# A change to a kernel

A Trainium2 kernel in raw Bass. Each change is traced through the code before it is run; then its result is given, and at the end why.

## The inputs

From the reference program:

~~~python
kernel_name = 'mk_conv_preact_d4_conv_nchw32_r4_dac04b'
~~~

The reference program's inputs, by name, type and shape:

~~~text
x: float32 [16, 32, 64, 64]
L0_conv_weight: float32 [32, 32, 3, 3]
L0_conv_bias: float32 [32]
L1_conv_weight_ih: float32 [96, 96]
L1_conv_bias_ih: float32 [96]
L1_conv_weight_hh: float32 [96, 32]
L1_conv_bias_hh: float32 [96]
L2_conv_w_real: float32 [32, 32, 16, 16]
L2_conv_w_imag: float32 [32, 32, 16, 16]
L3_conv_kernel_re: float32 [32, 32, 64, 33]
L3_conv_kernel_im: float32 [32, 32, 64, 33]
L3_conv_bias: float32 [32, 1, 1]
~~~

## The kernel

This version passes the check below. Parts that the changes do not touch are left out, as marked.

~~~python
import numpy as np
import concourse.bass as bass
from concourse import mybir
from contextlib import ExitStack
F32 = mybir.dt.float32
ALU = mybir.AluOpType
ACT = mybir.ActivationFunctionType
B, C, H, W = 16, 32, 64, 64
HM = 4
H4 = H // HM
P = HM * C
ROWS = H4 * W
KW = W // 2
NYQ = W // 2 + 1
MODES = 16
GB = 4
NG = B // GB
TILE = 2 * HM * B
XT = 2 * B
CHUNK_T = 16
CHUNK = CHUNK_T * XT
NCHUNK = 2 * H * 4 // CHUNK_T
PLANES = 3 * HM * B
EPS = 1e-5
WARM_X, WARM_CONV_NORM, WARM_SCAN_END, WARM_OPERAND, WARM_SQUARES, WARM_NORM = 6, 8, 8, 16, 8, 16
# ... lines 26 to 40 left out
    scale = np.where(kw == 0, 0.5, 2.0)[:, None] / (H * W)
# ... lines 42 to 45 left out
    parts = dict(ident=ident, fw=fw.reshape(P, -1), fh=fh.reshape(P, -1), ih=ih, iw=iw)
    return group.astype(np.float32), {k: v.astype(np.float32) for k, v in parts.items()}
KEPT_COLS = dict(ident=P, ih=P, iw=2 * W)
FORWARD_COLS = dict(fw=4 * NYQ, fh=2 * H)
def program(nc, x, conv_w, conv_b, scan_wi, scan_wh, scan_b, w2, w3, w9, out_b, group_d, const_d, out):
    ctx = ExitStack()
    with ctx:
        def sem(name):
            return ctx.enter_context(nc.semaphore(name))
        def sb(name, cols):
            return ctx.enter_context(nc.sbuf_tensor(name, [P, cols], F32))
        image = sb("image", B * ROWS)
        spec = sb("spec", 2 * H * 4 * XT)
# ... lines 59 to 63 left out
        conv_m = matrices[:, nf:nf + 5 * P]
# ... lines 65 to 67 left out
        psum = ctx.enter_context(nc.psum_tensor("psum", [P, 8, 512], F32))
        cm = {}
        for buf, widths in ((kept, KEPT_COLS), (forward_m, FORWARD_COLS)):
# ... lines 71 to 75 left out
        def sm(n):
            at[0] += n
            return small[:, at[0] - n:at[0]]
# ... lines 79 to 90 left out
        var, rstd_in = sm(16), sm(16)
        sc0, sh0, sc1, sh1 = sm(GB), sm(GB), sm(GB), sm(GB)
        bias_c, bias_o, eps_c = sm(1), sm(1), sm(1)
        bias_s = sm(6)
        bias_rz = sm(2)
        PADW = W + 2
        padded = [spec[:, i * H4 * PADW:(i + 1) * H4 * PADW] for i in range(2)]
        edges = [spec[:, (2 + i) * H4 * PADW:(3 + i) * H4 * PADW] for i in range(2)]
        HB = B * H4 // 2
        off = 4 * H4 * PADW
        def scan_buf():
            nonlocal off
            off += HB
            return spec[:, off - HB:off]
# ... lines 105 to 125 left out
        conv_w_in, scan_w_in, group_in, const_in = map(sem, ("conv_w_in", "scan_w_in", "group_in", "const_in"))
# ... lines 127 to 129 left out
        conv_zeroed, scan_zeroed, pads_zeroed, eps_set = map(sem, ("conv_zeroed", "scan_zeroed", "pads_zeroed", "eps_set"))
        table_in = sem("table_in")
        half0, half1 = sem("half0"), sem("half1")
        carried = sem("carried")
        stat0, stat1 = sem("stat0"), sem("stat1")
        sum0, sum1 = sem("sum0"), sem("sum1")
        dev0, dev1 = sem("dev0"), sem("dev1")
        padded_ready, edges_ready = sem("padded_ready"), sem("edges_ready")
        conv_done, conv_added = sem("conv_done"), sem("conv_added")
        columns_ready, last_columns = sem("columns_ready"), sem("last_columns")
        bias_ready = sem("bias_ready")
        state_ready = [sem(f"state_ready{h}") for h in range(2)]
        sedge_ready = [sem(f"sedge_ready{h}") for h in range(2)]
        r_sum, z_sum, n_sum = [[sem(f"{g}_sum{h}") for h in range(2)] for g in "rzn"]
# ... lines 144 to 169 left out
        def steps_mean(n):
            return 1 + n + 2
        def steps_var(n):
            return steps_mean(n) + 3
        def steps_all(n):
            return steps_var(n) + 2
        KGN = steps_all(GB)
        EXTRA0 = steps_all(1) + steps_all(GB - 1) - KGN
        HALF_ADDED = 4 + 15 - 4
        L2_ADDED = 3 + 2 * HALF_ADDED
        STAT3 = 10
        ENERGY = 8.0 / (H * W) ** 2
        ds = bass.ds
        def images(j, n=GB):
            return image[:, ds(j * (GB * ROWS), n * ROWS)]
        def to_cols(op, j, u, cols, *func, **kw_):
            dst = columns.rearrange("p (w b h) -> p w b h", b=B, h=H4)[:, cols, ds(j * GB + u, 1), :] \
                .rearrange("p w o h -> p (o h) w")
            src = image[:, ds(j * (GB * ROWS) + u * ROWS, ROWS)].rearrange("p (h w) -> p h w", w=W)[:, :, cols]
            return op(dst, src, *func, **kw_)
        def to_stage(copy, j, q, *func, rows_=slice(0, H4)):
            src = images(j)[:, q * 2 * ROWS:(q + 1) * 2 * ROWS].rearrange("p (b h w) -> p b h w", b=2, w=W)
            dst = stage[:, q * 2 * ROWS:(q + 1) * 2 * ROWS].rearrange("p (h b w) -> p b h w", b=2, w=W)
            return copy(dst[:, :, rows_], src[:, :, rows_], *func)
        def to_by_h(copy, k, q, ri, *func):
            banks, chans = (2, 3) if k < 5 else (1, 2)
            at_ = (2 * k + 4) % 8
            src = psum[H * q:H * q + H, at_:at_ + banks, 0:4 * NYQ * chans] \
                .rearrange("p n (c r m) -> p n c r m", c=chans, r=2)[:, :, :, ri]
            dst = by_h[H * ri:H * ri + H, :].rearrange("p (q m c) -> p q m c", q=2, c=C)[:, q, :, 6 * k:6 * k + banks * chans] \
                .rearrange("p m (n c) -> p n c m", n=banks)
            return copy(dst, src, *func)
        def to_spectrum(copy, j, n, *func):
            if n < 8:
                g, t = n // 4, n % 4
                src = psum[:, n, :].rearrange("p (b r k) -> p b r k", b=GB, r=2)
                dst = spec[:, :].rearrange("p (g k t r b) -> p g t b r k", g=2, k=H, t=4, r=2)
                dst = dst[:, g, t, ds(j * GB, GB)]
            else:
                src = psum[:, 0, 0:2 * 16 * GB].rearrange("p (b r k) -> p b r k", b=GB, r=2)
                dst = spec9.rearrange("p (k r b) -> p b r k", k=16, r=2)[:, ds(j * GB, GB)]
            return copy(dst, src, *func)
        def positive(multiply, slot, m, columns_):
            src = columns_[C * m:C * m + C, :].rearrange("p (t r b) -> p t r b", r=2, b=B)
            dst = diag[slot][C * m:C * m + C, :].rearrange("p (t k q b) -> p t k q b", k=3, q=4, b=B)[:, :, 1:3, m, :]
            scale = rstd[C * m:C * m + C, :].unsqueeze(1).unsqueeze(1).broadcast_to([C, CHUNK_T, 2, B])
            return multiply(dst, src, scale, ALU.mult)
        def negative(activation, slot, m):
            d = diag[slot][C * m:C * m + C, :].rearrange("p (t k q b) -> p t k q b", k=3, q=HM, b=B)
            return activation(d[:, :, 0, m, :], d[:, :, 2, m, :], ACT.Copy, scale=-1.0)
        def chunk(c):
            return spec[:, ds(c * CHUNK, CHUNK)]
        def low_result(t, m, half):
            return psum[C * t:C * t + C, 2 * half:2 * half + 2, :] \
                .rearrange("p n (k r q b) -> p (n k) r q b", k=4, r=2, q=4)[:, :, :, m, :]
        def low_copy(m, half):
            return l2_copy[C * m:C * m + C, half * CHUNK // 2:(half + 1) * CHUNK // 2] \
                .rearrange("p (k r b) -> p k r b", r=2, b=B)
        def add_low(add, t, m, half):
            res = low_copy(m, half) if t == 3 else low_result(t, m, half)
            low = spec[C * m:C * m + C, 2 * half * CHUNK:2 * (half + 1) * CHUNK] \
                .rearrange("p (k t r b) -> p k t r b", t=4, r=2, b=B)[:, :, t]
            return add(low, low, res, ALU.add)
        ON_POOL = [(3, m) for m in range(HM)]
        BY_ACT, BY_DVE = (0, 1, 3, 4, 6, 7), (2, 5)
        T_ORDER = (4, 6, 0, 2, 5, 7, 1, 3)
        def to_kw(copy, k, x_, ri, *func):
            src = psum[H * x_:H * x_ + H, 2 * k:2 * k + 2, :].rearrange("p n (o r h) -> p (n o) r h", o=4, r=2)[:, :, ri]
            dst = by_kw[H * ri:H * ri + H, :].rearrange("p (x h o) -> p x o h", x=2, o=C)[:, x_, 8 * k:8 * k + 8]
            return copy(dst, src, *func)
        block = ctx.enter_context(nc.Block())
        @block.sync
        def _(sp):
            for u in range(GB):
                sp.dma_start(image[:, u * ROWS:(u + 1) * ROWS], x[:, u * ROWS:(u + 1) * ROWS]).then_inc(x_first[u], 16)
            sp.wait_ge(conv_w_in, 16 * 8)
            for j in range(1, NG):
                sp.dma_start(images(j), x[:, j * GB * ROWS:(j + 1) * GB * ROWS]).then_inc(x_in[j], 16)
            sp.wait_ge(scan_zeroed, 1)
            sv = scan_m[:, :].rearrange("p (k m) -> p k m", m=P)
            for hi in range(HM):
                lo, up = max(0, hi - 1), min(HM, hi + 2)
                sp.dma_start(sv[C * hi:C * hi + C, 0:3, C * lo:C * up],
                             scan_wi[:, :, C * (lo - hi + 1):C * (up - hi + 1)]).then_inc(scan_w_in, 16)
                sp.dma_start(sv[C * hi:C * hi + C, 6:9, C * hi:C * hi + C], scan_wh).then_inc(scan_w_in, 16)
            sp.dma_start(sv[0:C, 3:6, 0:C], scan_wi[:, :, 2 * C:3 * C]).then_inc(scan_w_in, 16)
            sp.dma_start(sv[C:2 * C, 3:6, P - C:P], scan_wi[:, :, 0:C]).then_inc(scan_w_in, 16)
            sp.dma_start(kept[:, :], const_d[:, 0:sum(KEPT_COLS.values())]).then_inc(const_in, 16)
            sp.dma_start(forward_m, const_d[:, sum(KEPT_COLS.values()):]).then_inc(const_in, 16)
            sp.wait_ge(state_ready[0], W)
            sp.wait_ge(state_ready[1], W)
            sp.dma_start(w2_m, w2).then_inc(w2_in, 16)
            for i in range(4):
                sp.wait_ge(l2_done, i + 1)
                sp.dma_start(w3_m[i], w3[:, i * 1024:(i + 1) * 1024]).then_inc(w3_in[i], 16)
            sp.wait_ge(mix_done, 1)
            sp.dma_start(w3_m[0], w9).then_inc(w3_in[0], 16)
            with sp.Fori(1, NCHUNK // 4) as q:
                for i in range(4):
                    sp.wait_ge(mix_done, q * 4 + (i - 2))
                    slot = (i + 1) % 4
                    sp.dma_start(w3_m[slot], w3[:, ds(q * 4096 + i * 1024, 1024)]).then_inc(w3_in[slot], 16)
            with sp.Fori(0, NG - 1) as j:
                sp.wait_ge(image_done, j * 16 + 16)
                sp.dma_start(out[:, ds(j * (GB * ROWS), GB * ROWS)], images(j)).then_inc(stored, 16)
            last = (NG - 1) * GB * ROWS
            for i in range(4):
                sp.wait_ge(image_done, (NG - 1) * 16 + 4 * (i + 1))
                band = [t[:, last:last + GB * ROWS].rearrange("p (b i m) -> p b i m", b=GB, i=4)[:, :, i] for t in (out, image)]
                sp.dma_start(band[0], band[1]).then_inc(stored, 16)
            sp.wait_ge(stored, 16 * (NG + 3))
        @block.gpsimd
        def _(pool):
# ... lines 283 to 285 left out
                pool.dma_start(bias_c[q, :], conv_b).then_inc(conv_b_in, 16)
            for hm in range(HM):
                q = slice(C * hm, C * hm + C)
                pool.dma_start(bias_o[q, :], out_b).then_inc(small_in, 16)
                pool.dma_start(bias_s[q, :], scan_b).then_inc(small_in, 16)
            nc.gpsimd.memset(scan_m[:, :], 0.0).then_inc(scan_zeroed, 1)
            with pool.Fori(0, W) as w:
                for h in range(2):
                    pool.wait_ge(state_ready[h], w + 1)
                    col = image[:, h * (B // 2 * ROWS):(h + 1) * (B // 2 * ROWS)] \
                        .rearrange("p (n w) -> p n w", w=W)[:, :, ds(w, 1)]
                    nc.gpsimd.tensor_tensor(col, col, state[h].unsqueeze(2), ALU.add).then_inc(added[h], 1)
            pool.wait_ge(t_done, 8)
            to_stage(nc.gpsimd.tensor_copy, 1, 0).then_inc(staged[0], 1)
            with pool.Fori(2, NG) as j:
                pool.wait_ge(t_done, j * 8)
                for q in range(2):
                    to_stage(nc.gpsimd.tensor_copy, j, q).then_inc(staged[q], 1)
            pool.wait_ge(w_done, 6 * NG)
            for i in range(2):
                nc.gpsimd.memset(diag[i], 0.0).then_inc(diag_zeroed, 1)
            pool.wait_ge(diag_zeroed, 2)
            pool.wait_ge(h_act, 6 * NG)
            pool.wait_ge(h_dve, 3 * NG)
            pool.wait_ge(stat2, B + 8)
            for c in range(4):
                if c >= 2:
                    pool.wait_ge(l2_done, c - 1)
                positive(nc.gpsimd.tensor_tensor, c % 2, 3, chunk(c)).then_inc(l2_pool, 1)
            for half in range(2):
                pool.wait_ge(l2_moved, HM * (half + 1))
                pool.wait_ge(sq_done, 2 * half + 3)
                for i, (t, m) in enumerate(ON_POOL):
                    pool.wait_ge(*((l2_pool_added, half * HM + i) if i or half else (l2_pool, 4)))
                    add_low(nc.gpsimd.tensor_tensor, t, m, half).then_inc(l2_pool_added, 1)
            pool.wait_ge(l2_pool_added, HM * 2)
            nc.gpsimd.memset(diag[2], 0.0).then_inc(diag_zeroed, 1)
            pool.wait_ge(sq_summed, 4)
            nc.gpsimd.memset(diag[3], 0.0).then_inc(diag_zeroed, 1)
# ... lines 325 to 344 left out
        def _(pe):
# ... lines 346 to 348 left out
            def keep_warm(n, data):
                for _ in range(n):
                    mm(psum[:, 4, 0:P], data, data, start=True, stop=True)
            def sum0_of(lo, n, need):
                pe.wait_ge(stat0, need)
                mm(psum[:, 7, 2 * lo:2 * (lo + n)], group_m[:, :], mv0[:, 2 * lo:2 * (lo + n)],
                   start=True, stop=True).then_inc(sum0, 1)
            def sum1_of(lo, n, need):
                pe.wait_ge(stat1, need)
                mm(psum[:, 6, 2 * lo:2 * (lo + n)], group_m[:, :], mv1[:, 2 * lo:2 * (lo + n)],
                   start=True, stop=True).then_inc(sum1, 1)
            def conv_group(j, first, last):
                for u in range(GB):
                    if u == 1 and not first:
                        sum1_of(0, GB, (j - 1) * KGN + steps_mean(GB))
                    if u == 3 and not last:
                        sum0_of(0, GB, (j + 1) * KGN + (EXTRA0 + steps_mean(GB)))
                    xn = padded[u % 2].rearrange("p (h w) -> p h w", w=PADW)
                    en = edges[u % 2].rearrange("p (h w) -> p h w", w=PADW)
                    pe.wait_ge(padded_ready, j * GB + (u + 1))
                    for half in range(2):
                        n = 2 * u + half
                        if not (first and n < 4):
                            pe.wait_ge(conv_added, j * 8 + (n - 3))
                        for kx in range(3):
                            mm(psum[:, n % 4, :], cv[:, kx, :], xn[:, 8 * half:8 * half + 8, kx:kx + W],
                               start=kx == 0, stop=False)
                    if first and u == 0:
                        sum0_of(1, GB - 1, steps_all(1) + steps_mean(GB - 1))
                    pe.wait_ge(edges_ready, j * (4 * GB) + 4 * (u + 1))
                    for half in range(2):
                        n = 2 * u + half
                        mm(psum[:, n % 4, :], cv[:, 3, :], en[:, 8 * half:8 * half + 8, 0:W],
                           start=False, stop=False)
                        mm(psum[:, n % 4, :], cv[:, 4, :], en[:, 8 * half:8 * half + 8, 2:2 + W],
                           start=False, stop=True).then_inc(conv_done, 1)
            pe.wait_ge(group_in, 16)
            sum0_of(0, 1, steps_mean(1))
            pe.wait_ge(pads_zeroed, 8)
            keep_warm(WARM_X, sedge[0])
            pe.wait_ge(conv_w_in, 16 * 8)
            conv_group(0, True, False)
            with pe.Fori(1, NG - 1) as j:
                conv_group(j, False, False)
            conv_group(NG - 1, False, True)
            sum1_of(0, GB - 1, (NG - 1) * KGN + steps_mean(GB - 1))
            keep_warm(WARM_CONV_NORM, group_m)
            sum1_of(GB - 1, 1, (NG - 1) * KGN + steps_all(GB - 1) + steps_mean(1))
            keep_warm(WARM_CONV_NORM, group_m)
            def from_column(h, w):
                for g, bank in ((0, 0), (1, 1), (2, 3)):
                    mm(psum[:, 4 * h + bank, 0:HB], sv[:, 6 + g, :], columns[:, ds(w * (2 * HB) + h * HB, HB)],
                       start=True, stop=bank == 3)
            def banks_free(h, w):
                pe.wait_ge(r_gate[h], w - 1)
                pe.wait_ge(z_gate[h], w - 1)
                pe.wait_ge(reset_done[h], w - 1)
            def from_state(h, w):
                pe.wait_ge(state_ready[h], w)
                for g in (0, 2, 1):
                    mm(psum[:, 4 * h + g, 0:HB], sv[:, g, :], state[h], start=g == 2, stop=False)
                pe.wait_ge(sedge_ready[h], w * 2)
                for g, s in ((0, r_sum), (2, n_sum), (1, z_sum)):
                    mm(psum[:, 4 * h + g, 0:HB], sv[:, 3 + g, :], sedge[h], start=False, stop=True).then_inc(s[h], 1)
            pe.wait_ge(scan_w_in, 16 * 10)
            pe.wait_ge(columns_ready, B // 2)
# ... lines 415 to 424 left out
            def scan_step(w):
                from_state(0, w)
                banks_free(1, w)
                from_column(1, w)
                from_state(1, w)
                banks_free(0, w + 1)
                from_column(0, w + 1)
# ... lines 432 to 510 left out
            def tiles(weights, planes, bank, done, starts=True):
                wt = weights.rearrange("p (t r o) -> p t r o", r=2, o=C)
                pl = planes.rearrange("p (t m) -> p t m", m=PLANES)
                for k in range(CHUNK_T // 4):
                    for r, from_, to in ((0, 64, 192), (1, 0, 128)):
                        for q in range(4):
                            o = psum[C * q:C * q + C, bank, TILE * k:TILE * k + TILE]
                            t = 4 * k + q
                            last = mm(o, wt[:, t, r, :], pl[:, t, from_:to], start=starts and k == 0 and r == 0,
                                      stop=r == 1, skip_group_check=True)
                last.then_inc(done, 1)
            def sum_squares(s_):
                pe.wait_ge(sq_done, s_ + 2 + s_ // 4)
                mm(psum[:, 6 + s_ // 4, :], group_m, squares[s_], start=s_ % 4 == 0, stop=s_ % 4 == 3
                   ).then_inc(sq_summed, 1)
# ... lines 526 to 542 left out
            def mix(s_, slot, bank, weights_in, y_needed, starts=True):
                pe.wait_ge(w3_in[slot], weights_in)
                pe.wait_ge(pos_ready, s_ * 3 + 3)
                pe.wait_ge(pos_pool, s_ + 1)
                pe.wait_ge(neg_ready, s_ * 4 + 4)
                if y_needed is not None:
                    pe.wait_ge(y_moved, y_needed)
                tiles(w3_m[slot], diag[slot], bank, mix_done, starts)
# ... lines 551 to 578 left out
            def back(j, first, last_group=False):
                pe.wait_ge(a_act, j * 6 + 6)
                pe.wait_ge(a_dve, j * 2 + 2)
                for n in range(8):
                    if not first:
                        pe.wait_ge(image_done, j * 16 + (2 * n - 14))
                    for i in range(4):
                        last = mm(psum[:, n, P * i:P * i + P], kh[:, :, :, 4 * n + i], cm["ih"],
                                  start=True, stop=True)
                    last.then_inc(b_done, 1)
                if not last_group:
                    back_transposes(j + 1, False)
                pe.wait_ge(b_act, j * 8 + 8)
                pe.wait_ge(b_dve, j * 8 + 8)
                for n in range(8):
# ... lines 594 to 598 left out
                    for i in range(2):
                        for x_ in range(2):
                            at_ = 256 * i + 128 * x_
                            last = mm(psum[:, n, at_:at_ + 128], kwv[:, x_, 2 * n + i, :], cm["iw"], start=True, stop=True)
                    last.then_inc(c_done, 1)
            back_transposes(0, True)
            back(0, True)
# ... lines 606 to 608 left out
        @block.scalar
        def _(act):
            a = nc.scalar.activation
            def deviation(d, v_, lo, n, stat_sem, need, dev_sem):
                act.wait_ge(stat_sem, need)
                a(d[:, lo:lo + n], v_[:, lo:lo + n], ACT.Sqrt, bias=eps_c).then_inc(dev_sem, 1)
            def edge_rows(j, u):
                act.wait_ge(padded_ready, j * GB + (u + 1))
                xn = padded[u % 2].rearrange("p (h w) -> p h w", w=PADW)
                en = edges[u % 2].rearrange("p (h w) -> p h w", w=PADW)
                a(en[0:C, 1:H4, :], xn[P - C:P, 0:H4 - 1, :], ACT.Copy).then_inc(edges_ready, 1)
                a(en[C:2 * C, 0:H4 - 1, :], xn[0:C, 1:H4, :], ACT.Copy).then_inc(edges_ready, 1)
                a(en[2 * C:3 * C, 1:H4, 0:PADW - 1], xn[P - C:P, 0:H4 - 1, 1:PADW], ACT.Copy).then_inc(edges_ready, 1)
                a(en[3 * C:4 * C, 0:H4 - 1, 0:PADW - 1], xn[0:C, 1:H4, 1:PADW], ACT.Copy).then_inc(edges_ready, 1)
            def to_columns(j, images_):
                for u in images_:
                    to_cols(a, j, u, slice(0, W), ACT.Identity, scale=sc1[:, u:u + 1],
                            bias=sh1[:, u:u + 1]).then_inc(columns_ready, 1)
            def conv_group(j, first, last):
                for u in range(GB):
                    if u < GB - 1:
                        edge_rows(j, u + 1)
                    elif not last:
                        deviation(rstd_in0, var0, 0, GB, stat0, (j + 1) * KGN + (EXTRA0 + steps_var(GB)), dev0)
                        edge_rows(j + 1, 0)
                    if u == 1 and not first:
                        deviation(rstd_in1, var1, 0, GB, stat1, (j - 1) * KGN + steps_var(GB), dev1)
                    if u >= 2 and not first:
                        act.wait_ge(stat1, (j - 1) * KGN + KGN)
                        to_columns(j - 1, (2 * u - 4, 2 * u - 3))
            act.wait_ge(eps_set, 1)
            a(primed, eps_c, ACT.Sqrt).then_inc(table_in, 1)
            act.wait_ge(conv_zeroed, 1)
            cv = conv_m[:, :].rearrange("p (k m) -> p k m", m=P)
            for hi in range(HM):
                lo, up = max(0, hi - 1), min(HM, hi + 2)
                act.dma_start(cv[C * hi:C * hi + C, 0:3, C * lo:C * up],
                              conv_w[:, :, C * (lo - hi + 1):C * (up - hi + 1)]).then_inc(conv_w_in, 16)
            for quad in range(4):
                taps, rows_ = slice(0, C), slice(P - C, P)
                if quad % 2 == 0:
                    taps, rows_ = slice(2 * C, 3 * C), slice(0, C)
                kx = slice(0, 3, 2) if quad < 2 else slice(1, 2)
                act.dma_start(cv[C * quad:C * quad + C, slice(3, 5 if quad < 2 else 4), rows_],
                              conv_w[:, kx, taps]).then_inc(conv_w_in, 16)
            deviation(rstd_in0, var0, 0, 1, stat0, steps_var(1), dev0)
            edge_rows(0, 0)
            deviation(rstd_in0, var0, 1, GB - 1, stat0, steps_all(1) + steps_var(GB - 1), dev0)
            conv_group(0, True, False)
            with act.Fori(1, NG - 1) as j:
                conv_group(j, False, False)
            conv_group(NG - 1, False, True)
            before = (NG - 1) * KGN
            deviation(rstd_in1, var1, 0, GB - 1, stat1, before + steps_var(GB - 1), dev1)
            act.wait_ge(stat1, before + steps_all(GB - 1))
            to_columns(NG - 1, (0, 1))
            before += steps_all(GB - 1)
            deviation(rstd_in1, var1, GB - 1, 1, stat1, before + steps_var(1), dev1)
            to_columns(NG - 1, (2,))
            act.wait_ge(stat1, before + steps_all(1))
            to_cols(a, NG - 1, GB - 1, slice(0, W // 2), ACT.Identity, scale=sc1[:, GB - 1:GB],
                    bias=sh1[:, GB - 1:GB]).then_inc(columns_ready, 1)
            def state_edges(h, w):
                act.wait_ge(state_ready[h], w + 1)
                s = state[h].rearrange("p (b h) -> p b h", h=H4)
                e = sedge[h].rearrange("p (b h) -> p b h", h=H4)
                a(e[0:C, :, 1:H4], s[P - C:P, :, 0:H4 - 1], ACT.Copy).then_inc(sedge_ready[h], 1)
                a(e[C:2 * C, :, 0:H4 - 1], s[0:C, :, 1:H4], ACT.Copy).then_inc(sedge_ready[h], 1)
            def gates(h, w):
                act.wait_ge(r_sum[h], w)
                a(gr[h], psum[:, 4 * h, 0:HB], ACT.Sigmoid, bias=bias_rz[:, 0:1]).then_inc(r_gate[h], 1)
                act.wait_ge(z_sum[h], w)
                a(gz[h], psum[:, 4 * h + 1, 0:HB], ACT.Sigmoid, bias=bias_rz[:, 1:2]).then_inc(z_gate[h], 1)
            def candidate(h, w):
                act.wait_ge(pre_ready[h], w)
                a(gn[h], pre2[h], ACT.Tanh, bias=bias_s[:, 2:3]).then_inc(n_gate[h], 1)
            act.wait_ge(bias_ready, 1)
            def scan_step(w):
                gates(0, w)
                state_edges(1, w - 1)
                candidate(0, w)
                gates(1, w)
                state_edges(0, w)
                candidate(1, w)
# ... lines 693 to 703 left out
            def move_by_w(j):
                for i, n in enumerate(BY_ACT):
                    act.wait_ge(t_done, j * 8 + (n + 1))
                    a(by_w[:, 512 * n:512 * n + 512], psum[:, n, :], ACT.Copy).then_inc(t_act, 1)
# ... lines 708 to 728 left out
            def square(s_):
                if s_ >= 6:
                    act.wait_ge(sq_summed, s_ - 1)
                buf = squares[s_]
                a(buf, chunk(s_ % 4), ACT.Square).then_inc(sq_done, 1)
                if s_ % 4 == 0:
                    act.wait_ge(sq_done, s_ + 1 + s_ // 4)
                    a(buf[0:C, 0:B], buf[0:C, 0:B], ACT.Copy, scale=0.5).then_inc(sq_done, 1)
# ... lines 737 to 756 left out
            def negatives(s_, slot):
                for m in range(HM):
                    act.wait_ge(*((pos_ready, s_ * 3 + (m + 1)) if m < 3 else (pos_pool, s_ + 1)))
                    negative(a, slot, m).then_inc(neg_ready, 1)
            def move_y(c, i, need):
                act.wait_ge(mix_done, need)
                a(chunk(c), psum[:, i, :], ACT.Copy).then_inc(y_moved, 1)
            def move_nyquist(t):
                src = psum[C * t:C * t + C, 4, :].rearrange("p (k r q b) -> p r q k b", k=4, r=2, q=4)
                dst = nyq[0:C, :].rearrange("p (r q k t b) -> p r q k t b", r=2, q=4, k=4, b=B)
                for ri in range(2):
                    a(dst[:, ri, :, :, t], src[:, ri], ACT.Copy).then_inc(nyq_moved, 1)
            def full(q, with_nyquist=False):
                for i in range(4):
                    if with_nyquist:
                        move_nyquist(i)
                    negatives(q * 4 + (i + 1), (i + 1) % 4)
                    if i == 0:
                        move_y(q * 4 - 1, 3, q * 4 + 1)
                    else:
                        move_y(q * 4 + (i - 1), i - 1, q * 4 + (i + 1))
# ... lines 778 to 789 left out
            def move_transposes(j, order):
                for i, n in enumerate(order):
                    if i in BY_ACT:
                        act.wait_ge(a_done, j * 8 + (i + 1))
                        a(by_kh[:, 512 * n:512 * n + 512], psum[:, n, :], ACT.Copy).then_inc(a_act, 1)
            def move_kh(j):
                for k in range(4):
                    act.wait_ge(b_done, j * 8 + (2 * k + 2))
                    for ri in range(2):
                        to_kw(a, k, 0, ri, ACT.Copy).then_inc(b_act, 1)
# ... lines 800 to 808 left out
        def _(dve):
            v = nc.vector
            def chain(norm, lo, n, base):
                half_sem, stat_sem, sum_sem, dev_sem, bnv, mv_, gs_, sq_, var_, dev_in, bank, scale, shifted = norm
                cols = slice(lo, lo + n)
                m = mv_.rearrange("p (u k) -> p u k", k=2)[:, cols]
                g = gs_.rearrange("p (u k) -> p u k", k=2)[:, cols]
                q = sq_[:, cols]
                count = [0]
                def step(ins):
                    count[0] += 1
                    ins.then_inc(stat_sem, 1)
                def settle():
                    dve.wait_ge(stat_sem, base + count[0])
                def to_mean(halves):
                    dve.wait_ge(half_sem, halves)
                    step(v.memset(q, 0.0))
                    for u in range(lo, lo + n):
                        step(v.bn_aggr(mv_[:, 2 * u:2 * u + 2], bnv[:, 12 * u:12 * u + 12]))
                    settle()
                    step(v.tensor_tensor(q, m[:, :, 0], m[:, :, 0], ALU.mult))
                    settle()
                    step(v.tensor_tensor(m[:, :, 1], m[:, :, 1], q, ALU.add))
                    assert count[0] == steps_mean(n)
                def to_var(sums):
                    dve.wait_ge(sum_sem, sums)
                    step(v.tensor_copy(gs_[:, 2 * lo:2 * (lo + n)], psum[:, bank, 2 * lo:2 * (lo + n)]))
                    settle()
                    step(v.tensor_tensor(q, g[:, :, 0], g[:, :, 0], ALU.mult))
                    settle()
                    step(v.tensor_tensor(var_[:, cols], g[:, :, 1], q, ALU.subtract))
                    assert count[0] == steps_var(n)
                def to_scale(devs):
                    dve.wait_ge(dev_sem, devs)
                    step(v.reciprocal(scale[:, cols], dev_in[:, cols]))
                    settle()
                    step(v.scalar_tensor_tensor(out=shifted[:, cols], in0=g[:, :, 0], scalar=-1.0, in1=scale[:, cols],
                                                op0=ALU.mult, op1=ALU.mult))
                    settle()
                    assert count[0] == steps_all(n)
                return to_mean, to_var, to_scale
            norm0 = (half0, stat0, sum0, dev0, bn0, mv0, gs0, sq0, var0, rstd_in0, 7, sc0, sh0)
            norm1 = (half1, stat1, sum1, dev1, bn1, mv1, gs1, sq1, var1, rstd_in1, 6, sc1, sh1)
            def half_stats(bnv, half_sem, j, u, halves=(0, 1)):
                for k in [2 * u + half for half in halves]:
                    at_ = 6 * (k % 8)
                    v.bn_stats(bnv[:, at_:at_ + 6],
                               image[:, ds(j * (GB * ROWS) + 512 * k, 512)]).then_inc(half_sem, 1)
            def normalise(j, u, first):
                if not (first and u < 2):
                    dve.wait_ge(conv_done, j * 8 + 2 * (u - 1))
                xn = padded[u % 2].rearrange("p (h w) -> p h w", w=PADW)
                v.tensor_scalar(xn[:, :, 1:1 + W],
                                image[:, ds(j * (GB * ROWS) + u * ROWS, ROWS)].rearrange("p (h w) -> p h w", w=W),
                                sc0[:, u:u + 1], sh0[:, u:u + 1], ALU.mult, ALU.add).then_inc(padded_ready, 1)
            def add_conv(j, u, halves=(0, 1)):
                for half in halves:
                    dve.wait_ge(conv_done, j * 8 + (2 * u + half + 1))
                    part = image[:, ds(j * (GB * ROWS) + (2 * u + half) * 512, 512)]
                    v.scalar_tensor_tensor(out=part, in0=psum[:, (2 * u + half) % 4, :], scalar=bias_c[:, 0:1],
                                           in1=part, op0=ALU.add, op1=ALU.add).then_inc(conv_added, 1)
            def conv_group(j, first, last):
                before1 = chain(norm1, 0, GB, (j - 1) * KGN) if not first else None
                next0 = chain(norm0, 0, GB, (j + 1) * KGN + EXTRA0) if not last else None
                for u in range(GB):
                    if u < GB - 1:
                        normalise(j, u + 1, first)
                    elif not last:
                        next0[1](j + 3)
                    if u == 1 and not first:
                        before1[1](j)
                    if first and u == 1:
                        dve.wait_ge(conv_b_in, 16 * HM)
                    if not (first and u == 0):
                        add_conv(j, u - 1)
                        if not (first and u == 1):
                            dve.wait_ge(carried, j * GB + (u - 1))
                        dve.wait_ge(conv_added, j * 8 + 2 * u)
                        v.memset(carrier, 0.0).then_inc(carried, 1)
                        half_stats(bn1, half1, *((j - 1, GB - 1) if u == 0 else (j, u - 1)))
                    if u < GB - 1 and not last:
                        for i in ((0,), (1, 2), (3,))[u]:
                            half_stats(bn0, half0, j + 1, i)
                    if u == 0 and not first:
                        before1[0](j * 8)
                    if u == 1 and not first:
                        before1[2](j)
                    if u == 2 and not last:
                        next0[0](j * 8 + 16)
                    if u == GB - 1 and not last:
                        next0[2](j + 3)
                        normalise(j + 1, 0, False)
            v.memset(conv_m[:, :], 0.0).then_inc(conv_zeroed, 1)
            v.memset(eps_c, EPS).then_inc(eps_set, 1)
            for i in range(2):
                xn = padded[i].rearrange("p (h w) -> p h w", w=PADW)
                v.memset(xn[:, :, 0:1], 0.0).then_inc(pads_zeroed, 1)
                v.memset(xn[:, :, PADW - 1:PADW], 0.0).then_inc(pads_zeroed, 1)
                v.memset(edges[i], 0.0).then_inc(pads_zeroed, 1)
                v.memset(sedge[i], 0.0).then_inc(pads_zeroed, 1)
            dve.wait_ge(x_first[0], 16)
            half_stats(bn0, half0, 0, 0)
            one, rest = chain(norm0, 0, 1, 0), chain(norm0, 1, GB - 1, steps_all(1))
            one[0](2)
            dve.wait_ge(x_first[1], 16)
            half_stats(bn0, half0, 0, 1)
            one[1](1)
            dve.wait_ge(pads_zeroed, 8)
            one[2](1)
            normalise(0, 0, True)
            for u in range(2, GB):
                dve.wait_ge(x_first[u], 16)
                half_stats(bn0, half0, 0, u)
            rest[0](8)
            rest[1](2)
            rest[2](2)
# ... lines 925 to 943 left out
            to_cols(v.tensor_scalar, NG - 1, GB - 1, slice(W // 2, W), sc1[:, GB - 1:GB], sh1[:, GB - 1:GB],
                    ALU.mult, ALU.add).then_inc(last_columns, 1)
            dve.wait_ge(small_in, 16 * 8)
            v.tensor_tensor(bias_rz, bias_s[:, 0:2], bias_s[:, 3:5], ALU.add).then_inc(bias_ready, 1)
            for h in range(2):
                if h == 1:
# ... lines 950 to 976 left out
            def step2(ins):
                n2[0] += 1
                ins.then_inc(stat2, 1)
            def settle2():
                dve.wait_ge(stat2, n2[0])
            m16 = mv.rearrange("p (b k) -> p b k", k=2)
            g16 = gs.rearrange("p (b k) -> p b k", k=2)
            def mean_of_all():
                dve.wait_ge(half2, 32)
                for b in range(B):
                    step2(v.bn_aggr(mv[:, 2 * b:2 * b + 2], bn[:, 12 * b:12 * b + 12]))
                settle2()
                step2(v.tensor_tensor(sq, m16[:, :, 0], m16[:, :, 0], ALU.mult))
                settle2()
                step2(v.tensor_tensor(m16[:, :, 1], m16[:, :, 1], sq, ALU.add))
                assert n2[0] == B + 2
            def variance_of_all():
                dve.wait_ge(sum2, 1)
                step2(v.tensor_copy(gs, psum[:, 1, 0:2 * B]))
                settle2()
                step2(v.tensor_tensor(sq, g16[:, :, 0], g16[:, :, 0], ALU.mult))
                settle2()
                step2(v.tensor_tensor(var, g16[:, :, 1], sq, ALU.subtract))
                assert n2[0] == B + 5
            def move_by_w(j):
                for n in BY_DVE:
                    dve.wait_ge(t_done, j * 8 + (n + 1))
                    v.tensor_copy(by_w[:, 512 * n:512 * n + 512], psum[:, n, :]).then_inc(t_dve, 1)
# ... lines 1005 to 1068 left out
            def step3(ins):
                n3[0] += 1
                ins.then_inc(stat3, 1)
            def settle3():
                dve.wait_ge(stat3, n3[0])
# ... lines 1074 to 1095 left out
            def positives(s_, slot, columns_, need):
                if need is not None:
                    dve.wait_ge(mix_done, need)
                for m in range(3):
                    positive(v.tensor_tensor, slot, m, columns_).then_inc(pos_ready, 1)
            def full(q):
                for i in range(4):
                    positives(None, (i + 1) % 4, chunk(q * 4 + i), q * 4 + (i - 2))
# ... lines 1104 to 1130 left out
            def move_transposes(j, order):
                for i, n in enumerate(order):
                    if i in BY_DVE:
                        dve.wait_ge(a_done, j * 8 + (i + 1))
                        v.tensor_copy(by_kh[:, 512 * n:512 * n + 512], psum[:, n, :]).then_inc(a_dve, 1)
            def move_kh(j):
                for k in range(4):
                    dve.wait_ge(b_done, j * 8 + (2 * k + 2))
                    for ri in range(2):
                        to_kw(v.tensor_copy, k, 1, ri).then_inc(b_dve, 1)
            def add_result(j):
                for n in range(8):
                    dve.wait_ge(c_done, j * 8 + (n + 1))
                    for i in range(2):
                        part = images(j).rearrange("p (b h w) -> p h b w", b=GB, w=W)[:, 2 * n + i]
                        res = psum[:, n, 256 * i:256 * i + 256].rearrange("p (b w) -> p b w", b=GB)
                        v.scalar_tensor_tensor(out=part, in0=res, scalar=bias_o[:, 0:1], in1=part,
                                               op0=ALU.add, op1=ALU.add).then_inc(image_done, 1)
# ... lines 1149 to 1159 left out
def kernel(x, L0_conv_weight, L0_conv_bias, L1_conv_weight_ih, L1_conv_bias_ih, L1_conv_weight_hh,
# ... lines 1161 to 1163 left out
    def rows(a, n=P):
        return np.ascontiguousarray(a).reshape(n, -1)
    x_l = rows(np.asarray(x).reshape(B, C, H4, HM, W).transpose(3, 1, 0, 2, 4))
    conv_w = np.ascontiguousarray(np.asarray(L0_conv_weight)[:, :, ::-1].transpose(1, 3, 2, 0)).reshape(C, 3, 3 * C)
# ... lines 1168 to 1176 left out
    group, parts = constants()
# ... lines 1178 to 1182 left out
    args = [nc.dram_tensor(f"{n}_dram", a.shape, F32, kind="ExternalInput").ap() for n, a in arrays.items()]
    args.append(nc.dram_tensor("out_dram", [P, B * ROWS], F32, kind="ExternalOutput").ap())
# ... lines 1185 to 1189 left out
~~~

## The check

Each version is built for the chip and then run in the instruction-level simulator with its race detector on. The run must end, and the outputs must be finite and agree with the reference within bounds. A version can fail by a data race, a semaphore race, a deadlock, NaN or inf, wrong values, a read of memory that it has not written, or a refusal by the build. The simulator fills memory that was never written with NaN and refuses most reads of bytes that still belong to an earlier tile.

## Change 1, to the kernel above

~~~diff
--- before.py
+++ after.py
@@ -94,8 +94,8 @@
         bias_s = sm(6)
         bias_rz = sm(2)
         PADW = W + 2
-        padded = [spec[:, i * H4 * PADW:(i + 1) * H4 * PADW] for i in range(2)]
-        edges = [spec[:, (2 + i) * H4 * PADW:(3 + i) * H4 * PADW] for i in range(2)]
+        upper = [spec[:, i * H4 * PADW:(i + 1) * H4 * PADW] for i in range(2)]
+        lower = [spec[:, (2 + i) * H4 * PADW:(3 + i) * H4 * PADW] for i in range(2)]
         HB = B * H4 // 2
         off = 4 * H4 * PADW
         def scan_buf():
@@ -134,7 +134,7 @@
         stat0, stat1 = sem("stat0"), sem("stat1")
         sum0, sum1 = sem("sum0"), sem("sum1")
         dev0, dev1 = sem("dev0"), sem("dev1")
-        padded_ready, edges_ready = sem("padded_ready"), sem("edges_ready")
+        norm_act, norm_pool = sem("norm_act"), sem("norm_pool")
         conv_done, conv_added = sem("conv_done"), sem("conv_added")
         columns_ready, last_columns = sem("columns_ready"), sem("last_columns")
         bias_ready = sem("bias_ready")
@@ -182,6 +182,12 @@
         ds = bass.ds
         def images(j, n=GB):
             return image[:, ds(j * (GB * ROWS), n * ROWS)]
+        def sc0_ready(j, u):
+            return steps_all(1) if j is None and u == 0 else EXTRA0 + KGN * (1 if j is None else j + 1)
+        def rows_of(buf, u):
+            return buf[u % 2].rearrange("p (h w) -> p h w", w=PADW)[:, :, 1:1 + W]
+        def source(j, u):
+            return image[:, ds(j * (GB * ROWS) + u * ROWS, ROWS)].rearrange("p (h w) -> p h w", w=W)
         def to_cols(op, j, u, cols, *func, **kw_):
             dst = columns.rearrange("p (w b h) -> p w b h", b=B, h=H4)[:, cols, ds(j * GB + u, 1), :] \
                 .rearrange("p w o h -> p (o h) w")
@@ -242,7 +248,7 @@
         def _(sp):
             for u in range(GB):
                 sp.dma_start(image[:, u * ROWS:(u + 1) * ROWS], x[:, u * ROWS:(u + 1) * ROWS]).then_inc(x_first[u], 16)
-            sp.wait_ge(conv_w_in, 16 * 8)
+            sp.wait_ge(conv_w_in, 16 * 6)
             for j in range(1, NG):
                 sp.dma_start(images(j), x[:, j * GB * ROWS:(j + 1) * GB * ROWS]).then_inc(x_in[j], 16)
             sp.wait_ge(scan_zeroed, 1)
@@ -289,6 +295,21 @@
                 pool.dma_start(bias_o[q, :], out_b).then_inc(small_in, 16)
                 pool.dma_start(bias_s[q, :], scan_b).then_inc(small_in, 16)
             nc.gpsimd.memset(scan_m[:, :], 0.0).then_inc(scan_zeroed, 1)
+            def normalise_parts(j, u, first=False):
+                pool.wait_ge(stat0, sc0_ready(None if first else j, u))
+                if not (first and u < 2):
+                    pool.wait_ge(conv_done, j * 8 + 2 * (u - 1))
+                up, lo, x_ = rows_of(upper, u), rows_of(lower, u), source(j, u)
+                for q, to, of in ((slice(P - C, P), up[P - C:P, 1:H4], x_[P - C:P, 0:H4 - 1]),
+                                  (slice(C, 2 * C), lo[C:2 * C], x_[C:2 * C]),
+                                  (slice(0, C), lo[0:C, 0:H4 - 1], x_[0:C, 1:H4])):
+                    nc.gpsimd.tensor_scalar(to, of, sc0[q, u:u + 1], sh0[q, u:u + 1],
+                                            ALU.mult, ALU.add).then_inc(norm_pool, 1)
+            pool.wait_ge(pads_zeroed, 10)
+            for u in range(GB):
+                normalise_parts(0, u, True)
+            for t in range(GB, B):
+                normalise_parts(t // GB, t % GB)
             with pool.Fori(0, W) as w:
                 for h in range(2):
                     pool.wait_ge(state_ready[h], w + 1)
@@ -363,30 +384,26 @@
                         sum1_of(0, GB, (j - 1) * KGN + steps_mean(GB))
                     if u == 3 and not last:
                         sum0_of(0, GB, (j + 1) * KGN + (EXTRA0 + steps_mean(GB)))
-                    xn = padded[u % 2].rearrange("p (h w) -> p h w", w=PADW)
-                    en = edges[u % 2].rearrange("p (h w) -> p h w", w=PADW)
-                    pe.wait_ge(padded_ready, j * GB + (u + 1))
+                    both = [b_[u % 2].rearrange("p (h w) -> p h w", w=PADW) for b_ in (upper, lower)]
+                    pe.wait_ge(norm_act, j * (2 * GB) + 2 * (u + 1))
+                    pe.wait_ge(norm_pool, j * (3 * GB) + 3 * (u + 1))
                     for half in range(2):
                         n = 2 * u + half
                         if not (first and n < 4):
                             pe.wait_ge(conv_added, j * 8 + (n - 3))
                         for kx in range(3):
-                            mm(psum[:, n % 4, :], cv[:, kx, :], xn[:, 8 * half:8 * half + 8, kx:kx + W],
-                               start=kx == 0, stop=False)
+                            for i, rows_ in enumerate(both):
+                                o = slice(i * (P // 2), (i + 1) * (P // 2))
+                                last_mm = mm(psum[o, n % 4, :], cv[:, kx, o], rows_[:, 8 * half:8 * half + 8, kx:kx + W],
+                                             start=kx == 0, stop=kx == 2)
+                        last_mm.then_inc(conv_done, 1)
                     if first and u == 0:
                         sum0_of(1, GB - 1, steps_all(1) + steps_mean(GB - 1))
-                    pe.wait_ge(edges_ready, j * (4 * GB) + 4 * (u + 1))
-                    for half in range(2):
-                        n = 2 * u + half
-                        mm(psum[:, n % 4, :], cv[:, 3, :], en[:, 8 * half:8 * half + 8, 0:W],
-                           start=False, stop=False)
-                        mm(psum[:, n % 4, :], cv[:, 4, :], en[:, 8 * half:8 * half + 8, 2:2 + W],
-                           start=False, stop=True).then_inc(conv_done, 1)
             pe.wait_ge(group_in, 16)
             sum0_of(0, 1, steps_mean(1))
-            pe.wait_ge(pads_zeroed, 8)
+            pe.wait_ge(pads_zeroed, 10)
             keep_warm(WARM_X, sedge[0])
-            pe.wait_ge(conv_w_in, 16 * 8)
+            pe.wait_ge(conv_w_in, 16 * 6)
             conv_group(0, True, False)
             with pe.Fori(1, NG - 1) as j:
                 conv_group(j, False, False)
@@ -612,14 +629,13 @@
             def deviation(d, v_, lo, n, stat_sem, need, dev_sem):
                 act.wait_ge(stat_sem, need)
                 a(d[:, lo:lo + n], v_[:, lo:lo + n], ACT.Sqrt, bias=eps_c).then_inc(dev_sem, 1)
-            def edge_rows(j, u):
-                act.wait_ge(padded_ready, j * GB + (u + 1))
-                xn = padded[u % 2].rearrange("p (h w) -> p h w", w=PADW)
-                en = edges[u % 2].rearrange("p (h w) -> p h w", w=PADW)
-                a(en[0:C, 1:H4, :], xn[P - C:P, 0:H4 - 1, :], ACT.Copy).then_inc(edges_ready, 1)
-                a(en[C:2 * C, 0:H4 - 1, :], xn[0:C, 1:H4, :], ACT.Copy).then_inc(edges_ready, 1)
-                a(en[2 * C:3 * C, 1:H4, 0:PADW - 1], xn[P - C:P, 0:H4 - 1, 1:PADW], ACT.Copy).then_inc(edges_ready, 1)
-                a(en[3 * C:4 * C, 0:H4 - 1, 0:PADW - 1], xn[0:C, 1:H4, 1:PADW], ACT.Copy).then_inc(edges_ready, 1)
+            def normalise(j, u, first=False):
+                act.wait_ge(stat0, sc0_ready(None if first else j, u))
+                if not (first and u < 2):
+                    act.wait_ge(conv_done, j * 8 + 2 * (u - 1))
+                up, lo, x_ = rows_of(upper, u), rows_of(lower, u), source(j, u)
+                for to, of, q in ((up, x_, slice(0, P - C)), (lo, x_, slice(2 * C, P))):
+                    a(to[q], of[q], ACT.Identity, scale=sc0[q, u:u + 1], bias=sh0[q, u:u + 1]).then_inc(norm_act, 1)
             def to_columns(j, images_):
                 for u in images_:
                     to_cols(a, j, u, slice(0, W), ACT.Identity, scale=sc1[:, u:u + 1],
@@ -627,10 +643,10 @@
             def conv_group(j, first, last):
                 for u in range(GB):
                     if u < GB - 1:
-                        edge_rows(j, u + 1)
+                        normalise(j, u + 1, first)
                     elif not last:
                         deviation(rstd_in0, var0, 0, GB, stat0, (j + 1) * KGN + (EXTRA0 + steps_var(GB)), dev0)
-                        edge_rows(j + 1, 0)
+                        normalise(j + 1, 0)
                     if u == 1 and not first:
                         deviation(rstd_in1, var1, 0, GB, stat1, (j - 1) * KGN + steps_var(GB), dev1)
                     if u >= 2 and not first:
@@ -644,15 +660,11 @@
                 lo, up = max(0, hi - 1), min(HM, hi + 2)
                 act.dma_start(cv[C * hi:C * hi + C, 0:3, C * lo:C * up],
                               conv_w[:, :, C * (lo - hi + 1):C * (up - hi + 1)]).then_inc(conv_w_in, 16)
-            for quad in range(4):
-                taps, rows_ = slice(0, C), slice(P - C, P)
-                if quad % 2 == 0:
-                    taps, rows_ = slice(2 * C, 3 * C), slice(0, C)
-                kx = slice(0, 3, 2) if quad < 2 else slice(1, 2)
-                act.dma_start(cv[C * quad:C * quad + C, slice(3, 5 if quad < 2 else 4), rows_],
-                              conv_w[:, kx, taps]).then_inc(conv_w_in, 16)
+            act.dma_start(cv[P - C:P, 0:3, 0:C], conv_w[:, :, 2 * C:3 * C]).then_inc(conv_w_in, 16)
+            act.dma_start(cv[0:C, 0:3, P - C:P], conv_w[:, :, 0:C]).then_inc(conv_w_in, 16)
             deviation(rstd_in0, var0, 0, 1, stat0, steps_var(1), dev0)
-            edge_rows(0, 0)
+            act.wait_ge(pads_zeroed, 10)
+            normalise(0, 0, True)
             deviation(rstd_in0, var0, 1, GB - 1, stat0, steps_all(1) + steps_var(GB - 1), dev0)
             conv_group(0, True, False)
             with act.Fori(1, NG - 1) as j:
@@ -854,13 +866,6 @@
                     at_ = 6 * (k % 8)
                     v.bn_stats(bnv[:, at_:at_ + 6],
                                image[:, ds(j * (GB * ROWS) + 512 * k, 512)]).then_inc(half_sem, 1)
-            def normalise(j, u, first):
-                if not (first and u < 2):
-                    dve.wait_ge(conv_done, j * 8 + 2 * (u - 1))
-                xn = padded[u % 2].rearrange("p (h w) -> p h w", w=PADW)
-                v.tensor_scalar(xn[:, :, 1:1 + W],
-                                image[:, ds(j * (GB * ROWS) + u * ROWS, ROWS)].rearrange("p (h w) -> p h w", w=W),
-                                sc0[:, u:u + 1], sh0[:, u:u + 1], ALU.mult, ALU.add).then_inc(padded_ready, 1)
             def add_conv(j, u, halves=(0, 1)):
                 for half in halves:
                     dve.wait_ge(conv_done, j * 8 + (2 * u + half + 1))
@@ -871,9 +876,7 @@
                 before1 = chain(norm1, 0, GB, (j - 1) * KGN) if not first else None
                 next0 = chain(norm0, 0, GB, (j + 1) * KGN + EXTRA0) if not last else None
                 for u in range(GB):
-                    if u < GB - 1:
-                        normalise(j, u + 1, first)
-                    elif not last:
+                    if u == GB - 1 and not last:
                         next0[1](j + 3)
                     if u == 1 and not first:
                         before1[1](j)
@@ -896,15 +899,17 @@
                     if u == 2 and not last:
                         next0[0](j * 8 + 16)
                     if u == GB - 1 and not last:
+                        dve.wait_ge(norm_act, j * (2 * GB) + 2 * GB)
+                        dve.wait_ge(norm_pool, j * (3 * GB) + 3 * GB)
                         next0[2](j + 3)
-                        normalise(j + 1, 0, False)
-            v.memset(conv_m[:, :], 0.0).then_inc(conv_zeroed, 1)
+            v.memset(conv_m[:, 0:3 * P], 0.0).then_inc(conv_zeroed, 1)
             v.memset(eps_c, EPS).then_inc(eps_set, 1)
             for i in range(2):
-                xn = padded[i].rearrange("p (h w) -> p h w", w=PADW)
-                v.memset(xn[:, :, 0:1], 0.0).then_inc(pads_zeroed, 1)
-                v.memset(xn[:, :, PADW - 1:PADW], 0.0).then_inc(pads_zeroed, 1)
-                v.memset(edges[i], 0.0).then_inc(pads_zeroed, 1)
+                for buf in (upper[i], lower[i]):
+                    sides = buf.rearrange("p (h w) -> p h w", w=PADW)[:, :, 0:PADW:PADW - 1]
+                    v.memset(sides, 0.0).then_inc(pads_zeroed, 1)
+                v.memset(upper[i][P - C:P, 0:PADW], 0.0).then_inc(pads_zeroed, 1)
+                v.memset(lower[i][0:C, (H4 - 1) * PADW:], 0.0).then_inc(pads_zeroed, 1)
                 v.memset(sedge[i], 0.0).then_inc(pads_zeroed, 1)
             dve.wait_ge(x_first[0], 16)
             half_stats(bn0, half0, 0, 0)
@@ -913,9 +918,8 @@
             dve.wait_ge(x_first[1], 16)
             half_stats(bn0, half0, 0, 1)
             one[1](1)
-            dve.wait_ge(pads_zeroed, 8)
+            dve.wait_ge(pads_zeroed, 10)
             one[2](1)
-            normalise(0, 0, True)
             for u in range(2, GB):
                 dve.wait_ge(x_first[u], 16)
                 half_stats(bn0, half0, 0, u)
~~~

### Trace

1. Hunks in order.
- `padded`/`edges` become `upper`/`lower`, at the same four `spec` slices.
- `padded_ready`/`edges_ready` become `norm_act`/`norm_pool`.
- Helpers `sc0_ready`, `rows_of` and `source` are added.
- SP waits `conv_w_in` for 16*6.
- Pool gains `normalise_parts` on `upper`, `lower`, `image`, `sc0`, `sh0`, three `norm_pool` increments per image.
- PE: six M=64 matmuls per half into banks 0-3, `conv_done` at the end of each half; `pads_zeroed` 10 and `conv_w_in` 96.
- ACT: `edge_rows` becomes `normalise`, two `norm_act` increments; weight DMAs go from 8 to 6.
- DVE: `normalise` is removed, waits are added before `next0[2]`, `conv_m` is zeroed only over 3P columns, and the pad memsets are rewritten.

2. Weights. Input block hi feeds output m through weight block m-hi+1. `cv[P-C:P, 0:3, 0:C]` takes `2*C:3*C`: hi=-1, m=0 gives block 2, correct. `cv[0:C, 0:3, P-C:P]` takes `0:C`: hi=4, m=3 gives block 0, correct. The regular DMA for hi=3 writes columns 64:128 and the one for hi=0 writes 0:64, so neither overlaps. Column block 32:64 of rows 96:128 and block 64:96 of rows 0:32 stay zero from `v.memset(conv_m[:, 0:3 * P], 0.0)`. PE reads only `cv[:, kx, o]` with kx 0..2, so columns 3P:5P need no value. DMA count: 4+2=6, matching 16*6.

3. Buffer contents. `upper`: ACT writes partitions 0:96, Pool writes 96:128 rows 1..15 from `x_` rows 0..14. `lower`: ACT writes 64:128, Pool writes 32:64 and also 0:32 rows 0..14 from rows 1..15. Row 0 of `upper[96:]` and row 15 of `lower[0:32]` come from memsets, and columns 0 and 65 from `0:PADW:PADW-1`, which selects exactly 0 and 65. Every element that the kx windows read is written. The values equal the old edge terms, so the arithmetic holds.

4. Operands. Pool ops read and write SBUF only, all on the same partitions with starts 96, 32 and 0. The ACT ops start at 0 and 64. Matmul outputs start at PSUM partitions 0 and 64, with 64 columns of weights. Does the second `start=True` in a bank damage the first group? The Trainium skill's PSUM page says `first_mm` clears only the quadrants written; 0-63 and 64-127 are distinct. `last_mm.then_inc(conv_done, 1)` sits on the later matmul, and the skill's TensorE page says matmuls complete in program order. No loss of partial sums.

5. `stat0` numbers. steps_mean(1)=4, steps_all(1)=9, steps_all(3)=11, KGN=12, EXTRA0=8. `sc0_ready(None,0)`=9; `sc0_ready(None,1)`=20=9+11; `sc0_ready(1,0)`=32; `sc0_ready(3,u)`=56. Each is the count after both scale and shift have been written. With register j, `KGN * (... j + 1)` and `EXTRA0 + ...` put the integer on the left; nothing printed settles whether the expression class takes that, and no fault is assumed.

6. Reuse of the slots. Image (j,u) overwrites slot u%2, last read by image u-2. Both engines wait `conv_done` at j*8+2*(u-1): j=1,u=0 gives 6, images 0..2 of group 0, and slot 0 was last read by image 2. Correct. First trips u=0,1 skip it and rest on `pads_zeroed` 10. The last, j=3,u=3, waits 28, image 1 of group 3. PE waits `norm_act` 2 and `norm_pool` 3 first, finally 32 and 48; the totals are 16*2 and 16*3.

7. Reuse of `sc0`. `next0[2]` for group j+1 overwrites columns 0:4. DVE first waits `norm_act` j*8+8 and `norm_pool` j*12+12, so all four images of j have been read. In the start-up, `one[2]` writes column 0 and `rest[2]` columns 1:4, disjoint. `add_conv` overwrites the image only after `conv_done`, which follows PE's waits on both norm counters. These orders are closed.

8. Can the new waits form a cycle? At DVE u=3, `norm_act` 8(j+1) needs ACT `normalise(j, 3)`, issued at ACT u=2 and needing `conv_done` j*8+4. PE gets there with `conv_added` needs met by DVE u=0. PE's `sum0_of` at u=3 needs the mean from DVE u=2; PE image 3 needs `conv_added` 3 and 4 of the group, produced at DVE u=2. ACT then does `deviation` on the variance of DVE u=3, and `normalise(j+1, 0)` needs `next0[2]`, which needs only that deviation and the norm counts. At start-up ACT performs the first deviation before waiting `pads_zeroed`, whose memsets precede everything else on DVE. No cycle.

9. Pad memsets, traced one by one. For i=0: M1 `v.memset(sides)` on `upper[0]`, all partitions, columns 0 and 65 of rows 0..15. M2 the same on `lower[0]`. M3 `v.memset(upper[i][P - C:P, 0:PADW], 0.0)`: partitions 96..127, elements 0..65. M4 `v.memset(lower[i][0:C, (H4 - 1) * PADW:], 0.0)`: partitions 0..31, elements 990..1055. M5 `sedge`. Five per i, total 10, matching the waits. Do M1 and M3 share bytes? Yes: elements 0 and 65 of partitions 96..127. M2 and M4 share elements 990 and 1055 of partitions 0..31. The old memsets (column 0, column 65, `edges[i]`, `sedge[i]`) were all disjoint.

10. Does anything order M1 before M3? Between them stand only M2 and its increment; the first wait on DVE afterwards is `dve.wait_ge(x_first[0], 16)`, and `pads_zeroed` is awaited much later. Both write 0.0, so values cannot differ; the question is only the detector. The Trainium skill's VectorE page warns that the drain is not a visibility fence and that a same-engine hazard takes a semaphore, though it measured read-after-write with nothing between, and says one intervening op removes that case. On write-after-write it does not say.

11. The kernel gives evidence. `carrier` is written only by `v.memset(carrier, 0.0).then_inc(carried, 1)`, and the printed user of `carried` is DVE itself, `dve.wait_ge(carried, j * GB + (u - 1))`, just before the next write. That wait orders two same-engine writes of the same zeros, with many DVE ops between them. Pool likewise waits `diag_zeroed` 2 before its own `positive` writes into `diag`, and each `chain` settles before rewriting `q`. Every repeated DVE write that is printed is separated by a wait on its own completion. M1/M3 and M2/M4 are the exception.

12. Remaining places. The `upper`/`lower` extents equal the old slices, so the scan buffers after `off` do not move. Pool's scan loop starts after all its parts have been issued, and `state_ready` depends on later work. Lines 59-63, 65-67, 105-125 and 127-129, which could alias `conv_m` or `columns`, are left out.

13. Weighing. Counts, contents, weights and slot reuse all close. The one thing left is the unordered overlapping pair of DVE memsets, present on every schedule and met at the very start. If the detector takes same-queue writes as ordered, the version should pass, with Pool's writes into `upper` the riskiest access, closed by `pe.wait_ge(norm_pool, j * (3 * GB) + 3 * (u + 1))`. The `carried` guard makes the stricter reading more likely, so the forecast is a data race on the pad cells.

Verdict before the run: it fails with a data race (chance of passing: 40 in 100).

### Result

The version failed with a data race.

~~~text
RaceCondition: Single-core race (core 0)
WRITE(spec) without proper synchronization with prior op WRITE(spec) which is DVE instruction #3, but this WRITE is only synchronized with DVE instructions through #0.
Prior Instruction I-3524 : DVE Memset out=[dt.float32@spec_set:[[16384, 128], [66, 16], [65, 2]]] mode=Const constant=0  update:S[pads_zeroed]++1
Current Instruction I-3526 : DVE Memset out=[dt.float32@spec_set+1572864:[[16384, 32], [1, 66]]] mode=Const constant=0  update:S[pads_zeroed]++1
~~~

## Trying a fix

Steps 9 to 11 found this. I-3524 is M1 on `upper[0]` and I-3526 is M3 on partitions 96 to 127; they share elements 0 and 65, unordered. M2 and M4 do likewise. The repair keeps M3 and M4 off the side columns.

~~~diff
--- before.py
+++ after.py
@@ -909,6 +909,6 @@
                     sides = buf.rearrange("p (h w) -> p h w", w=PADW)[:, :, 0:PADW:PADW - 1]
                     v.memset(sides, 0.0).then_inc(pads_zeroed, 1)
-                v.memset(upper[i][P - C:P, 0:PADW], 0.0).then_inc(pads_zeroed, 1)
-                v.memset(lower[i][0:C, (H4 - 1) * PADW:], 0.0).then_inc(pads_zeroed, 1)
+                v.memset(upper[i][P - C:P, 1:1 + W], 0.0).then_inc(pads_zeroed, 1)
+                v.memset(lower[i][0:C, (H4 - 1) * PADW + 1:H4 * PADW - 1], 0.0).then_inc(pads_zeroed, 1)
                 v.memset(sedge[i], 0.0).then_inc(pads_zeroed, 1)
             dve.wait_ge(x_first[0], 16)
~~~

M3 now writes elements 1 to 64 and M4 elements 991 to 1054, while M1 and M2 keep every side cell. The union is unchanged, so no cell loses its zero, and the count stays 10. The old separate side memsets interleaved in address without a wait and passed, so exact cells should suffice. The remaining risk is a later fault hidden by this one, such as the two interleaved accumulation groups in one bank or a left-out line. Chance of passing: 83 in 100.

The patched version failed with a data race.

~~~text
RaceCondition: Serialization hazard (Pool instruction with Q7 core 6 writing SBUF partitions 96-111 then Pool instruction with Q7 core 0 writing SBUF partitions 96-111): the earlier instruction is Pool instruction #18 and engine Pool is only synchronized with Pool instructions through #4 when the current instruction issues; two Q7 cores both reading, or both writing, the same 16 SBUF partitions at the same time can corrupt data and hang the Pool engine (seen on trn2 hardware). Make the Pool engine wait for the earlier instruction's completion before it issues the current one.
Earlier instruction:
I-168 :  PL Memset out=[dt.float32@matrices_set+900:[[2560, 128], [1, 1152]]] mode=Const constant=0  update:S[scan_zeroed]++1
Current instruction:
[cut]
~~~

### A second try, on top of the first

The first try's cause held: its overlap is gone, and a fault it hid now shows. The earlier instruction, I-168, clears `scan_m` over all 128 partitions; counted from its start at 0, core 6 serves 96 to 111. The current one is cut; core 0 on 96 to 111 fits the first part of `normalise_parts`, which starts at `P - C`. Pool waits `stat0` and `pads_zeroed` before it, never `scan_zeroed`. The added parts set this off. The repair is to make Pool wait `scan_zeroed` 1 first. The same switch of cores recurs after the parts, when the scan loop's `tensor_tensor` spans all partitions from 0; its `state_ready` wait likely follows the parts, but rests on left-out lines. Waiting `norm_pool` for 3*B = 48 closes it directly. The parts' partition ranges are disjoint, so none needs waits between them.

~~~diff
--- before.py
+++ after.py
@@ -306,4 +306,5 @@
                     nc.gpsimd.tensor_scalar(to, of, sc0[q, u:u + 1], sh0[q, u:u + 1],
                                             ALU.mult, ALU.add).then_inc(norm_pool, 1)
+            pool.wait_ge(scan_zeroed, 1)
             pool.wait_ge(pads_zeroed, 10)
             for u in range(GB):
@@ -311,4 +312,5 @@
             for t in range(GB, B):
                 normalise_parts(t // GB, t % GB)
+            pool.wait_ge(norm_pool, 3 * B)
             with pool.Fori(0, W) as w:
                 for h in range(2):
~~~

Pool now issues the part at partition 96 only after its memset has completed, and the scan loop only after all 48 part increments. Both counts are reached by Pool's own issued work, and no part needs the scan loop, so neither wait adds a cycle. Matching parts of successive images keep their cores. What remains is a third fault met later, in the two accumulation groups of one bank or in left-out lines. Chance of passing: 82 in 100.

The patched version passed the check.

The last run passed, in the simulator and not on a chip. It confirms that the two waits together remove the report on Pool's cores, with no further fault behind it. No run tested `pool.wait_ge(norm_pool, 3 * B)` alone, and its need rests on left-out `state_ready` lines, as the try says. The patch cures both faults and keeps the change whole. It gives up the overlap of Pool's `scan_m` memset with its first part.

## Why change 1 failed

The rule comes from the first message: overlapping writes on one DVE queue need a wait that covers the earlier one, or an explicit drain, between them, equal values or not. Before the change, column 0, column 65, `edges[i]` and `sedge[i]` were disjoint, so these memsets needed none.

Both writes store 0.0, so either order leaves the same bytes. Only the checker objects to this pair; that is an argument from the code, not run on a chip.

The first fault hid a second. Its rule is in the second message: two Q7 cores must not both read, or both write, the same 16 partitions at the same time, which was seen on trn2 hardware to be able to corrupt data and hang the Pool engine. Cores are counted from the operand's start partition, and issue order alone does not hold them apart. Before the change, the next printed Pool compute after the `scan_m` memset was the scan loop's `tensor_tensor`, which also starts at partition 0, so each core kept its own partitions.

The trace in hindsight. The forecast was right; steps 9 to 11 decided it by listing the ten memsets and finding the shared elements. Step 11 overstates its evidence: not every repeated DVE write that is printed has a wait on its own completion between the two. `move_by_w` rewrites `by_w` behind `t_done`, and the old `normalise` rewrote `padded` behind `conv_done`.

The trace missed the second fault. Step 4 checked the start partitions of Pool's operands but did not ask which core serves them, and no step tested the `scan_m` memset against the new parts. Step 13 therefore counted the DVE pair as the one thing left, and named Pool's writes into `upper` as the riskiest access only for their order against PE.

Step 8 reaches the right conclusion with two loose reasons. The memsets of `conv_m` and `eps_c` come before the pad memsets on DVE. `next0[2]` also stands behind `add_conv(j, 2)`, which waits for `conv_done` of image 2. PE reaches that count without `normalise(j + 1, 0)`, so no cycle follows.

On the order that step 12 leaves to later work: PE waits for `norm_pool` 48 before the last image's matmuls, so a `state_ready` increment that follows the last `conv_done` also follows Pool's parts. The lines that increment `state_ready` are left out, so whether the second added wait was needed is not settled.

Step 5's doubt about `KGN * (... j + 1)` is settled, since the patched version keeps those lines and passes. Step 10 left write-after-write open; the first message settles it for the checker. Step 12 names left-out lines that may alias buffers; the pass shows no fault from them.

To carry over. When a full clear is split into several memsets on one engine, list each one's partitions and elements and check that any two that share a cell have a wait that covers the earlier one, or an explicit drain, between them, even when both write zero. When Pool gains an operation with a new start partition, count its Q7 cores from that start. Where two different cores would both read, or both write, the same 16 partitions, see that Pool waits, directly or through another engine, for the earlier instruction's completion.
